# A change to a kernel

A Trainium2 kernel in raw Bass. Each change is traced through the code before it is run; then its result is given, and at the end why.

## The kernel

This version passes the check below. Parts that the changes do not touch are left out, as marked.

~~~python
import math
from contextlib import ExitStack
import concourse.bass as bass
from concourse import mybir
ALU = mybir.AluOpType
ACT = mybir.ActivationFunctionType
AX = mybir.AxisListType
F32 = mybir.dt.float32
BF16 = mybir.dt.bfloat16
I32 = mybir.dt.int32
U32 = mybir.dt.uint32
P = 128
HEADS, HD = 16, 8
EX = 2 * HD
HALF = HEADS // 2
LN_EPS, L2_EPS = 1e-5, 1e-12
PARTS = 3
Q_PART = (0, 0, 0, 1, 1, 2)
K_PART = (0, 1, 2, 0, 1, 0)
Q_PART = (0, 0, 0, 1, 1, 2)
K_PART = (0, 1, 2, 0, 1, 0)
ROWS = len(Q_PART) * EX
SHIFT_ROWS = ROWS + PARTS
def decoder_layer(nc, t, out):
    B, S, D = t["x"].shape
    KEYS = t["ctx_1024"].shape[1]
    EXPERTS, _, FF3 = t["expert_w"].shape
    FF = FF3 // 3
    SF = t["shared_gateT"].shape[1]
    CH = SF // P
    TOK = B * S
    JP = 4
    NG = B // JP
    GT = JP * S
# ... lines 35 to 41 stand in the diff
    ROW = D + 4
    assert S == D == P and FF == P and HEADS * HD == D and GT == 512
    SCORE_SCALE = float(D) ** -0.5
    UNITS = ((0, 6), (6, 11), (11, 16))
    with ExitStack() as ctx:
        def sb(name, shape, dt=F32):
            return ctx.enter_context(nc.sbuf_tensor(name, shape, dt))
        def arena(name, size):
            start = nc.sbuf_base
            ctx.enter_context(nc.sbuf_tensor(name, [P, size // 4], F32))
            def phase():
                at = [start]
                def place(n, shape, dt=F32):
                    tile = nc.alloc_sbuf_tensor_at(n, shape, dt, offset=at[0])
                    words = 1
                    for d in shape[1:]:
                        words *= d
                    at[0] += -(-words * mybir.dt.size(dt) // 32) * 32
                    assert at[0] <= start + size, (n, at[0] - start)
                    return tile
                return place
            return phase
        def sem(name):
            return ctx.enter_context(nc.semaphore(name))
        bank = [ctx.enter_context(nc.psum_tensor(f"bank{i}", [P, 512], F32)) for i in range(8)]
        qparts = nc.dram_tensor("qparts", (NG, PARTS, EX, HEADS, GT), BF16).ap()
        kparts = nc.dram_tensor("kparts", (NG, PARTS, EX, HEADS, JK), BF16).ap()
        sorted_in = nc.dram_tensor("sorted_in", (SLOTS, ROW), F32).ap()
        routed = nc.dram_tensor("routed", (TOK + SLOTS, D), F32).ap()
        ident = sb("ident_s", [P, P])
        ident_b = sb("ident_b", [P, P], BF16)
        headmask = sb("headmask_s", [P, P])
        signs = sb("signs_s", [P, 2, P])
        signcol = sb("signcol_s", [P, 1])
        before_f = sb("before_f", [P, P])
        before = sb("before_b", [P, P], BF16)
        ones_b = sb("ones_b", [P, P], BF16)
        expert_no = sb("expert_no", [P, EXPERTS])
        tile_no = sb("tile_no", [P, TILES])
        token_no = sb("token_no", [P, B], I32)
        slot_no = sb("slot_no_s", [P, TILES], I32)
        wqkv = sb("wqkv", [P, 3 * D])
        bqkv = sb("bqkv", [P, 3 * D])
        wo = sb("wo", [P, D])
        bo = sb("bo", [P, D])
        m_col = sb("m_col", [P, 1])
        inv_scale = sb("inv_scale", [P, 4])
        map_w = sb("map_w", [P, 2, P])
        map_b = sb("map_b", [P, 2])
        fcw = sb("fcw", [P, 2, D])
        fcb = sb("fcb", [P, D])
        rw = sb("rw", [P, EXPERTS])
        sg = sb("sg", [P, SF])
        su = sb("su", [P, SF])
        sd = sb("sd", [P, CH, D])
        eps = sb("eps", [P, 1])
# ... lines 98 to 103 stand in the diff
        mv = sb("mv", [P, B, 2])
        std = sb("std", [P, B])
        rstd = sb("rstd", [P, B])
        xn = [sb(f"xn{i}", [P, JP, D]) for i in range(2)]
        s = {}
        for n in ("const_in", "weights_in", "fill_set", "filled", "cast", "map_ready", "esc", "esc_dve",
                  "inv_ready", "stat1", "mean1", "std1", "rstd1", "bias1", "xn1", "xT1p", "xT1", "qkvp", "qkv1",
                  "sq1", "ss1", "nrm1", "nmax1", "rn1", "qkn1", "qTp", "qT1", "kvp", "mt1", "mwp", "mw1", "yp",
# ... lines 112 to 125 stand in the diff
        k_sent = [[sem(f"k_sent{par}_{hf}") for hf in range(2)] for par in range(2)]
        t_in = [sem(f"t_in{i}") for i in range(RING)]
        t_out = [sem(f"t_out{i}") for i in range(RING)]
        y_in = [sem(f"y_in{i}") for i in range(NG // 2)]
        def seqs(tile, g, n=JP):
            return tile[:, bass.ds(g * n, n)]
        def is_first(g):
            return isinstance(g, int) and g == 0
        def wait_on_copy(v, semaphore, value):
            v.wait_ge(semaphore, value)
            v.tensor_copy(carrier[:], eps[:])
        CONSTS = [(ident, "ident"), (headmask, "headmask"), (signs, "signs"), (signcol, "signcol"),
                  (before_f, "before"), (expert_no, "expert_no"), (tile_no, "tile_no"), (token_no, "token_no"), (slot_no, "slot_no"),
                  (map_w, "fm_wT"), (map_b[:, 0:1], "fm_b"), (m_col, "m_col"),
                  (wqkv[:, 0:D], "L0_attn_Wq"), (wqkv[:, D:2 * D], "L0_attn_Wk"), (wqkv[:, 2 * D:3 * D], "L0_attn_Wv"),
                  (wo, "L0_attn_Wo")]
        ROWS_BCAST = [(bqkv[:, 0:D], "L0_attn_bq"), (bqkv[:, D:2 * D], "L0_attn_bk"),
                      (bqkv[:, 2 * D:3 * D], "L0_attn_bv"), (bo[:], "L0_attn_bo"), (fcb[:], "L0_xattn_fc_b")]
        LATE = [(fcw, "fc_wT"), (rw, "router_wT"), (sg, "shared_gateT"), (su, "shared_upT"), (sd, "shared_downT")]
        def ap_of(a):
            return a if isinstance(a, bass.AP) else a[:]
        def sp_phase0(sp):
            sp.dma_start(xs[:, 0:JP], x_seq(0)).then_inc(x_in[0], 16)
            for dst, name in CONSTS:
                sp.dma_start(ap_of(dst), t[name]).then_inc(s["const_in"], 16)
            for dst, name in ROWS_BCAST:
                sp.dma_start(dst, t[name].rearrange("(o f) -> o f", o=1).broadcast_to([P, D])).then_inc(s["const_in"], 16)
        N_CONST = 16 * (len(CONSTS) + len(ROWS_BCAST))
        def dve_phase0(v):
            v.memset(eps[:], LN_EPS)
            v.memset(ones_b[:], 1.0)
            v.memset(vals[:], 1.0).then_inc(s["set"], 1)
            v.wait_ge(s["const_in"], N_CONST)
            v.tensor_copy(ident_b[:], ident[:]).then_inc(s["cast"], 1)
            v.tensor_copy(before[:], before_f[:]).then_inc(s["cast"], 1)
            v.tensor_tensor(map_w[:], map_w[:], signs[:], ALU.mult).then_inc(s["map_ready"], 1)
            v.tensor_tensor(map_b[:, 1:2], map_b[:, 0:1], signcol[:], ALU.mult).then_inc(s["map_ready"], 1)
            v.wait_ge(s["esc"], 1)
            v.tensor_scalar(inv_scale[:, 1:2], inv_scale[:, 0:1], 1.0, None, ALU.add).then_inc(s["esc_dve"], 1)
            v.wait_ge(s["esc_dve"], 1)
            v.reciprocal(inv_scale[:, 2:3], inv_scale[:, 1:2]).then_inc(s["esc_dve"], 1)
        def act_phase0(a):
            a.wait_ge(s["const_in"], N_CONST)
            a.activation(inv_scale[:, 0:1], m_col[:], ACT.Exp, scale=-1.0).then_inc(s["esc"], 1)
            a.wait_ge(s["esc_dve"], 2)
# ... lines 171 to 176 stand in the diff
        sb1 = early()
        ln_stats = [sb1(f"ln_stats{k}", [P, JP, 6]) for k in range(2)]
        ln_mv = [sb1(f"ln_mv{k}", [P, JP, 2]) for k in range(2)]
        ln_std = [sb1(f"ln_std{k}", [P, JP]) for k in range(2)]
        ln_rstd = [sb1(f"ln_rstd{k}", [P, JP]) for k in range(2)]
        ln_bias = [sb1(f"ln_bias{k}", [P, JP]) for k in range(2)]
        xnT = [sb1(f"xnT{i}", [P, GT]) for i in range(2)]
        sq = sb1("sq", [P, JP, 2 * D])
        ss = sb1("ss", [P, JP * 2 * HEADS])
        nrm = sb1("nrm", [P, JP * 2 * HEADS])
        rn = sb1("rn", [P, JP * 2 * HEADS])
        qT = sb1("qT", [P, GT])
        mt = sb1("mt", [P, GT])
        mw = sb1("mw", [P, GT])
        xn2 = [sb1(f"xn2_{i}", [P, JP, D]) for i in range(2)]
        def sp_phase1(sp):
            sp.dma_start(seqs(xs, 1), x_seq(1)).then_inc(x_in[1], 16)
            with sp.Fori(1, NG // 2) as g2:
                for par in range(2):
                    sp.wait_ge(x_in[par], g2 * 16)
                    sp.dma_start(seqs(xs, g2 * 2 + par), x_seq(g2 * 2 + par)).then_inc(x_in[par], 16)
        def loop1(eng, step):
            def group(g2, k):
                if isinstance(g2, int):
                    g = g2 * 2 + k
                    return (g, g % 2, g // 2) if 0 <= g < NG else None
                return (g2 * 2 + k, k % 2, g2 + k // 2)
            def at(g2, k):
                step(group(g2, k + 3), group(g2, k + 2), group(g2, k + 1), group(g2, k))
            for i in range(-3, 0):
                at(0, i)
            with eng.Fori(0, NG // 2 - 2) as g2:
                at(g2, 0)
                at(g2, 1)
            for i in range(NG - 4, NG):
                at(0, i)
        def x_of(g, j):
            return xs[:, bass.ds(g * JP + j, 1)].rearrange("p o f -> p (o f)")
        def dve_phase1(v):
# ... lines 216 to 229 left out
            def step(first, front, middle, back):
# ... lines 231 to 234 left out
                if middle:
                    g, par, _ = middle
# ... lines 237 to 245 left out
                if back:
                    g, par, _ = back
# ... lines 248 to 254 left out
                if front:
                    g, par, _ = front
# ... lines 257 to 259 left out
                if middle:
                    g, par, _ = middle
# ... lines 262 to 268 left out
        def act_phase1(a):
# ... lines 270 to 277 left out
            def step(first, front, middle, back):
                if middle:
                    g, par, _ = middle
                    a.wait_ge(s["qkv1"], g * JP + JP)
                    a.activation(sq[:], qkv[par][:, :, 0:2 * D], ACT.Square).then_inc(s["sq1"], 1)
                if front:
                    g, par, _ = front
# ... lines 285 to 291 left out
                if first:
                    g, par, _ = first
                    normalise(g, 0, "bias1", xn[par], "xn1")
                if back:
                    g, par, _ = back
# ... lines 297 to 302 left out
                if back:
                    g = back[0]
                    a.wait_ge(s["xT2p"], g + 1)
                    a.copy(xT[:, bass.ds(g * GT, GT)], bank[7][:]).then_inc(s["xT2"], 1)
# ... lines 307 to 310 left out
            a.wait_ge(s["set"], 1)
            loop1(a, step)
        def pool_phase1(p):
            def step(first, front, middle, back):
                if middle:
                    g, par, _ = middle
                    p.wait_ge(s["rn1"], g + 1)
                    for j in range(JP):
                        qk = qkv[par][:, j, 0:2 * D].rearrange("p (h d) -> p h d", d=HD)
                        r = rn[:, j * 2 * HEADS:(j + 1) * 2 * HEADS].rearrange("p (h o) -> p h o", o=1).broadcast_to([P, 2 * HEADS, HD])
# ... lines 321 to 328 left out
        def pe_phase1(pe):
            def keep_streaming(n):
                for _ in range(n):
                    pe.matmul(bank[0][:, 0:3 * D], ident[:], wqkv[:], start=True, stop=True)
            def step(first, front, middle, back):
# ... lines 334 to 341 left out
                if front:
                    g, par, _ = front
                    pe.wait_ge(s["xn1"], g + 1)
                    for j in range(JP):
                        i = pe.transpose(bank[0][:, j * P:(j + 1) * P], xn[par][:, j], ident[:])
# ... lines 347 to 353 left out
                if middle:
                    g, par, _ = middle
                    keep_streaming(2)
                    for j in range(JP):
                        pe.wait_ge(s["qkn1"], g * JP + (j + 1))
                        i = pe.transpose(bank[5][:, j * P:(j + 1) * P], qkv[par][:, j, 0:D], ident[:])
# ... lines 360 to 364 left out
                if back:
                    g, par, _ = back
                    keep_streaming(3)
                    pe.wait_ge(s["xn2"], g + 1)
                    for j in range(JP):
                        i = pe.transpose(bank[7][:, j * P:(j + 1) * P], xn2[par][:, j], ident[:])
# ... lines 371 to 380 left out
        ctxT = sb2("ctxT_s", [P, JK])
        qf = [[qkv[par][:].rearrange("p j f -> p (j f)")[:, hf * GT:(hf + 1) * GT] for hf in range(2)] for par in range(2)]
        kf = [[sb2(f"kf{par}_{hf}", [P, JK])[:] for hf in range(2)] for par in range(2)]
        qpart = [[sb2(f"qpart{par}_{hf}", [P, PARTS, GT], BF16) for hf in range(2)] for par in range(2)]
        kpart = [[sb2(f"kpart{par}_{hf}", [P, PARTS, JK], BF16) for hf in range(2)] for par in range(2)]
        res_q = [sb2(f"res_q{hf}", [P, GT]) for hf in range(2)]
        res_k = [sb2(f"res_k{hf}", [P, JK]) for hf in range(2)]
        def loop2(eng, body):
            for par in range(2):
                body(par, par, 0)
            with eng.Fori(1, NG // 2) as g2:
                for par in range(2):
                    body(g2 * 2 + par, par, g2)
        def sp_phase2(sp):
# ... lines 395 to 412 left out
            for g in range(NG):
                if g < NG - 2:
# ... lines 415 to 424 left out
        def all_sent(eng, n):
            for par in range(2):
                for hf in range(2):
                    eng.wait_ge(q_sent[par][hf], n * 16)
                    eng.wait_ge(k_sent[par][hf], n * 16)
        def pe_phase2(pe):
            def body(g, par, g2):
                first = is_first(g)
                pe.wait_ge(c_in[par], g2 * 16 + 16)
                for j in range(JP):
                    i = pe.transpose(bank[0][:, j * KEYS:(j + 1) * KEYS], ctx_s[par][:, j], ident[0:KEYS, 0:KEYS])
# ... lines 436 to 439 left out
                for hf in range(2):
                    pe.matmul(bank[1 + hf][:, 0:JK], map_w[:, hf], ctxT[:], start=True, stop=True).then_inc(s["zkp"], 1)
                if not first:
                    pe.wait_ge(s["qhi"], g * 2)
                for hf in range(2):
                    pe.matmul(bank[3 + hf][:], map_w[:, hf], xT[:, bass.ds(g * GT, GT)],
# ... lines 446 to 449 left out
                for hf in range(2):
                    for j in range(JP):
                        i = pe.transpose(bank[5 + j // 2][0:KEYS, (j % 2) * 2 * P + hf * P:(j % 2) * 2 * P + (hf + 1) * P],
                                         kf[par][hf][:, j * KEYS:(j + 1) * KEYS], ident[:])
                i.then_inc(s["vp"], 1)
            pe.wait_ge(s["xT2"], NG)
            loop2(pe, body)
        def act_phase2(a):
# ... lines 458 to 465 left out
            def body(g, par, g2):
                a.wait_ge(s["ctxTp"], g + 1)
                a.copy(ctxT[:], bank[0][:, 0:JK]).then_inc(s["ctxT"], 1)
                for hf in range(2):
                    features(g, par, g2, hf, bank[1 + hf][:, 0:JK], kf[par][hf], kpart[par][hf],
                             "zkp", "kf", "khi", "klo", k_sent[par][hf])
                for hf in range(2):
                    features(g, par, g2, hf, bank[3 + hf][:], qf[par][hf], qpart[par][hf],
                             "zqp", "qf", "qhi", "qlo", q_sent[par][hf])
                a.wait_ge(s["vp"], g + 1)
                for jj in range(2):
                    a.copy(vals[:, bass.ds(g * JP + 2 * jj, 2), :, 0:EX],
                           bank[5 + jj][0:KEYS].rearrange("p (j e h) -> p j h e", j=2, e=EX)).then_inc(s["v_ready"], 1)
            a.wait_ge(s["map_ready"], 2)
            loop2(a, body)
        def dve_phase2(v):
            def body(g, par, g2):
                if not is_first(g):
                    v.wait_ge(s["qlo"], g * 2)
                for hf in range(2):
                    v.wait_ge(s["qhi"], g * 2 + (hf + 1))
                    v.tensor_tensor(res_q[hf][:], qf[par][hf], qpart[par][hf][:, 0], ALU.subtract).then_inc(s["qres"], 1)
                for hf in range(2):
                    v.wait_ge(s["qres"], g * 2 + (hf + 1))
                    v.tensor_copy(qpart[par][hf][:, 1], res_q[hf][:]).then_inc(s["qmid"], 1)
                for hf in range(2):
                    v.wait_ge(s["qmid"], g * 2 + (hf + 1))
                    v.tensor_tensor(qpart[par][hf][:, 2], res_q[hf][:], qpart[par][hf][:, 1], ALU.subtract).then_inc(s["qlo"], 1)
            loop2(v, body)
        def pool_phase2(p):
            def body(g, par, g2):
                if not is_first(g):
                    p.wait_ge(s["klo"], g * 2)
                for hf in range(2):
                    p.wait_ge(s["khi"], g * 2 + (hf + 1))
                    p.tensor_tensor(res_k[hf][:], kf[par][hf], kpart[par][hf][:, 0], ALU.subtract).then_inc(s["kres"], 1)
                for hf in range(2):
                    p.wait_ge(s["kres"], g * 2 + (hf + 1))
                    p.tensor_tensor(kpart[par][hf][:, 1], res_k[hf][:], eps_p[:].broadcast_to([P, JK]), ALU.add).then_inc(s["kmid"], 1)
# ... lines 505 to 522 stand in the diff
        mpart = sb3("mpart", [P, JA, PARTS + 1, HEADS], BF16)
        mT = [sb3(f"mT{i}", [P, S], BF16) for i in range(2)]
        prob = [sb3(f"prob{i}", [KEYS, 4, S]) for i in range(PROBS)]
        avs = sb3("avs_s", [P, 512])
        rden = sb3("rden_s", [P, HEADS])
# ... lines 528 to 546 stand in the diff
                    r, c = home(g, j)
                    sp.dma_start(qst[r][ROWS:SHIFT_ROWS, :, c * S:(c + 1) * S], mT[g % 2][at:at + PARTS * HEADS]).then_inc(m_in[r], 16)
        AV_BANK = (4, 5)
        FC, MT = slice(2 * P, 3 * P), slice(3 * P, 3 * P + S // 2)
        STEPS = 4 * B
        def pe_phase3(pe):
            def scores(b, u):
                r, c = home(b // JA, b % JA)
                h0, h1 = UNITS[u]
                n = b * len(UNITS) + u
# ... lines 557 to 563 stand in the diff
                    i = pe.matmul(bank[n % 2][:, (h - h0) * KEYS:(h - h0 + 1) * KEYS],
                                  qst[r][0:ROWS, h, c * S:(c + 1) * S], kst[r][0:ROWS, h, c * KEYS:(c + 1) * KEYS],
                                  start=True, stop=True)
                i.then_inc(s["ap"], 1)
            def turn_shift(g):
# ... lines 569 to 576 stand in the diff
                b, u = n // 4, n % 4
# ... lines 578 to 585 stand in the diff
                for c in range(4):
                    h = 4 * u + c
                    i = pe.matmul(bank[2 + n % 2][0:KEYS, c * S:(c + 1) * S],
                                  kst[r][0:SHIFT_ROWS, h, t * KEYS:(t + 1) * KEYS],
                                  qst[r][0:SHIFT_ROWS, h, t * S:(t + 1) * S], start=True, stop=True)
                i.then_inc(s["bp"], 1)
            def attend(n):
                b, u = n // 4, n % 4
                pe.wait_ge(s["expd"], n + 1)
                if u == 0 and b >= 2:
                    pe.wait_ge(s["avs"], b - 1)
                for c in range(4):
                    i = pe.matmul(bank[AV_BANK[b % 2]][32 * c:32 * c + EX + 1, u * P:(u + 1) * P],
                                  vals[:, b, 4 * u + c], prob[n % PROBS][:, c], start=True, stop=True)
                i.then_inc(s["avp"], 1)
            def turn_values(b):
                pe.wait_ge(s["avs"], b + 1)
                if b > 0:
                    pe.wait_ge(s["avn"], b)
                for u in range(4):
                    i = pe.transpose(bank[6][:, u * P:(u + 1) * P], avs[:, u * P:(u + 1) * P], ident[:])
                i.then_inc(s["tavp"], 1)
            def turn_back(b):
# ... lines 609 to 615 stand in the diff
            def project(b):
                pe.wait_ge(s["t2"], b + 1)
# ... lines 618 to 643 stand in the diff
                    turn_values(b - 1)
                if u == 3 and b >= 2:
                    project(b - 2)
            for k in range(4):
                attend(4 * (B - 1) + k)
            turn_back(B - 2)
            project(B - 2)
            turn_values(B - 1)
            turn_back(B - 1)
            project(B - 1)
        def dve_phase3(v):
            def maxima(b, u):
                h0, h1 = UNITS[u]
                n = b * len(UNITS) + u
                v.wait_ge(s["ap"], n + 1)
                v.tensor_reduce(mx[:, b % JA, h0:h1], bank[n % 2][:, 0:(h1 - h0) * KEYS].rearrange("p (h k) -> p h k", k=KEYS),
                                AX.X, ALU.max, negate=True).then_inc(s["amax"], 1)
            def parts(g):
                v.wait_ge(s["amax"], (g + 1) * (3 * JA))
                if g > 0:
                    v.wait_ge(s["mTp"], g)
                v.tensor_copy(mpart[:, :, 0], mx[:]).then_inc(s["mhi"], 1)
                v.wait_ge(s["mhi"], g + 1)
                v.tensor_tensor(mres[:], mx[:], mpart[:, :, 0], ALU.subtract).then_inc(s["mres"], 1)
                v.wait_ge(s["mres"], g + 1)
                v.tensor_copy(mpart[:, :, 1], mres[:]).then_inc(s["mmid"], 1)
                v.wait_ge(s["mmid"], g + 1)
                v.tensor_tensor(mpart[:, :, 2], mres[:], mpart[:, :, 1], ALU.subtract).then_inc(s["mlo"], 1)
            def divide(b):
                v.wait_ge(s["tavp"], b + 1)
                if b > 0:
                    v.wait_ge(s["x2"], b)
                av = bank[6][:].rearrange("p (h w) -> p h w", w=32)
                v.reciprocal(rden[:], av[:, :, EX:EX + 1].rearrange("p h o -> p (h o)")).then_inc(s["rden"], 1)
                v.wait_ge(s["rden"], b + 1)
                if b > 0:
                    v.wait_ge(s["t2p"], b)
                v.tensor_tensor(avn[:], av[:, :, 0:EX], rden[:].rearrange("p (h o) -> p h o", o=1).broadcast_to([P, HEADS, EX]),
                                ALU.mult).then_inc(s["avn"], 1)
            def add_attention(b):
                v.wait_ge(s["xb2"], b + 1)
                v.wait_ge(s["fcp"], b + 1)
                v.tensor_tensor(xs[:, b], bank[7][:, FC], xs[:, b], ALU.add).then_inc(s["x2"], 1)
# ... lines 687 to 703 stand in the diff
                    divide(b - 1)
                if b >= 2:
                    statistics(b - 2)
            add_attention(B - 2)
            divide(B - 1)
            statistics(B - 2)
            add_attention(B - 1)
            wait_on_copy(v, s["x2"], B)
            statistics(B - 1)
        def act_phase3(a):
            def copy_shift(g):
                a.wait_ge(s["mTp"], g + 1)
                if g >= 2:
                    a.wait_ge(m_in[home(g - 2, 0)[0]], shifts(g - 2))
                a.copy(mT[g % 2][:], bank[7][:, MT].bitcast(BF16)).then_inc(s["mT"], 1)
            def exponentials(n):
                a.wait_ge(s["bp"], n + 1)
                if n >= PROBS:
                    a.wait_ge(s["avp"], n - PROBS + 1)
                a.activation(prob[n % PROBS][:].rearrange("p c t -> p (c t)"), bank[2 + n % 2][0:KEYS], ACT.Exp,
                             scale=SCORE_SCALE).then_inc(s["expd"], 1)
            def copy_values(b):
                a.wait_ge(s["avp"], 4 * b + 4)
                if b > 0:
                    a.wait_ge(s["tavp"], b)
                a.copy(avs[:], bank[AV_BANK[b % 2]][:]).then_inc(s["avs"], 1)
            def copy_back(b):
                a.wait_ge(s["t2p"], b + 1)
# ... lines 732 to 743 stand in the diff
                    copy_back(b - 2)
            copy_values(B - 1)
            copy_back(B - 2)
            copy_back(B - 1)
        def pool_phase3(p):
            def add_bias(b):
                p.tensor_tensor(xs[:, b], xs[:, b], fcb[:], ALU.add).then_inc(s["xb2"], 1)
            p.wait_ge(s["xn2"], NG)
            for b in range(JA):
# ... lines 753 to 768 stand in the diff
        N_LG = B * EXPERTS
        h_rows = sb4("h_rows", [P, B, ROW])
        lgT = [sb4(f"lgT{i}", [EXPERTS, GT]) for i in range(2)]
        lg = sb4("lg_s", [P, N_LG])
        best = sb4("best", [P, B])
        wrk = sb4("wrk", [P, N_LG])
        low = sb4("low", [P, B])
        oh = sb4("oh_s", [P, N_LG])
        oh_b = sb4("oh_b", [P, N_LG], BF16)
        tot = sb4("tot", [P, N_LG])
        cum = sb4("cum", [P, N_LG])
        onesf = sb4("onesf", [P, N_LG])
        cnt = sb4("cnt", [P, EXPERTS])
        cnt_i = sb4("cnt_i", [P, EXPERTS], I32)
        tiles_f = sb4("tiles_f", [P, EXPERTS])
        tile_end = sb4("tile_end", [P, EXPERTS])
        adj = sb4("adj", [P, EXPERTS])
        esc = sb4("esc_s", [P, B])
        score = sb4("score_s", [P, B])
        posf = sb4("posf", [P, B])
        pos = sb4("pos_s", [P, B], I32)
        owner_w = sb4("owner_w", [P, TILES, EXPERTS])
        owner_f = sb4("owner_f", [P, TILES])
        owner = sb4("owner", [P, TILES], I32)
        s_g = [sb4(f"s_g{i}", [P, GT]) for i in range(2)]
        act = [sb4(f"act{i}", [P, GT]) for i in range(CH)]
        sb5 = early()
        t_row = [sb5(f"t_row{i}", [P, ROW]) for i in range(RING)]
        t_w = [sb5(f"t_w{i}", [P, FF3]) for i in range(RING)]
        t_hT = [sb5(f"t_hT{i}", [P, P]) for i in range(2)]
        t_sg = [sb5(f"t_sg{i}", [P, P]) for i in range(2)]
        t_act = [sb5(f"t_act{i}", [P, P]) for i in range(2)]
        t_no = [sb5(f"t_no{i}", [P, 1], I32) for i in range(RING)]
        t_y = [sb5(f"t_y{i}", [P, D]) for i in range(RING)]
        y_back = [sb4(f"y_back{i}", [P, 2 * JP, D]) for i in range(NG // 2)]
# ... lines 804 to 807 left out
        def dve_phase4(v):
# ... lines 809 to 820 left out
            v.wait_ge(s["stat3"], B)
            for b in range(B):
                i = v.bn_aggr(mv[:, b], stats3[:, b])
            i.then_inc(s["mean3"], 1)
            v.wait_ge(s["std3"], 1)
            step(v.reciprocal(rstd[:], std[:]))
            for g in range(NG):
# ... lines 828 to 834 left out
            v.wait_ge(s["lgtp"], NG)
# ... lines 836 to 919 left out
            for g in range(NG):
                if g == 0:
                    v.wait_ge(s["x3"], NG)
# ... lines 923 to 929 left out
        ALONE = NG - 2
        PACE = TILES // ((NG - ALONE) * CH)
# ... lines 932 to 944 left out
        def mixed(n, at):
            return n // PACE if n % PACE == at else None
        def act_phase4(a):
            a.wait_ge(s["mean3"], 1)
            a.activation(std[:], mv[:, :, 1], ACT.Sqrt, bias=eps[:]).then_inc(s["std3"], 1)
            for i in range(NG + 1):
                if i < NG:
                    a.wait_ge(s["hTp"], i + 1)
                    a.copy(xT[:, i * GT:(i + 1) * GT], bank[i % 2][:]).then_inc(s["hT"], 1)
# ... lines 954 to 960 left out
            def shared(g, par):
                for c in range(CH):
# ... lines 963 to 966 left out
                    if isinstance(g, int):
                        n = g * CH + c
                        if n == 1:
                            a.wait_ge(s["sc_ready"], 1)
                            a.wait_ge(s["h_kept"], NG)
# ... lines 972 to 1004 left out
        def pool_phase4(p):
            p.wait_ge(s["x2"], B)
# ... lines 1007 to 1009 left out
            for g in range(NG):
# ... lines 1011 to 1014 left out
            p.wait_ge(s["filled"], 16)
# ... lines 1016 to 1023 left out
        def pe_phase4(pe):
            for i in range(NG + 2):
                if i < NG:
# ... lines 1027 to 1029 left out
                    for j in range(JP):
                        m = pe.transpose(bank[i % 2][:, j * P:(j + 1) * P], xn[i % 2][:, j], ident[:])
                    m.then_inc(s["hTp"], 1)
                if 1 <= i <= NG:
                    pe.wait_ge(s["hT"], i)
                    pe.matmul(bank[BK_LOGITS[i % 2]][0:EXPERTS], rw[:], xT[:, (i - 1) * GT:i * GT], start=True, stop=True).then_inc(s["lgp"], 1)
                if i >= 2:
                    pe.wait_ge(s["lgT"], i - 1)
                    for j in range(JP):
                        b = (i - 2) * JP + j
                        m = pe.transpose(bank[BK_LG][:, b * EXPERTS:(b + 1) * EXPERTS], lgT[i % 2][:, j * P:(j + 1) * P], ident[0:EXPERTS, 0:EXPERTS])
# ... lines 1041 to 1048 left out
            def shared(g, par):
                first = is_first(g)
                for c in range(CH):
                    if not (first and c < 2):
                        pe.wait_ge(s["act"], g * CH + (c - 1))
                    pe.matmul(bank[BK_GATE[c % 2]][:], sg[:, c * P:(c + 1) * P], xT[:, bass.ds(g * GT, GT)], start=True, stop=True)
                    pe.matmul(bank[BK_UP[c % 2]][:], su[:, c * P:(c + 1) * P], xT[:, bass.ds(g * GT, GT)],
# ... lines 1056 to 1066 left out
            def mixed_gate(m):
                pe.wait_ge(s["act"], ALONE * CH + m)
                g = ALONE + m // CH
                pe.matmul(bank[MIX_GATE][:], sg[:, (m % CH) * P:(m % CH + 1) * P], xT[:, g * GT:(g + 1) * GT], start=True, stop=True)
            def mixed_up(m):
                g = ALONE + m // CH
                pe.matmul(bank[MIX_UP][:], su[:, (m % CH) * P:(m % CH + 1) * P], xT[:, g * GT:(g + 1) * GT],
# ... lines 1074 to 1084 left out
            def turn(n, r, k):
# ... lines 1086 to 1088 left out
                i = pe.transpose(bank[TILE_TURN][:, 0:P], t_row[r][:, 0:D], ident[:])
# ... lines 1090 to 1115 left out
            turn(0, 0, 0)
            gate_up(0, 0)
            turn(1, 1, 0)
            loop_tiles(body)
        def sp_phase4(sp):
            def load_ring(n0, again):
                expert = [sp.value_load(owner[0:1, bass.ds(n0 + r, 1)], min_val=0, max_val=EXPERTS - 1) for r in range(RING)]
                for r in range(RING):
                    if again:
                        sp.wait_ge(s["tyd"], n0 + (r + 1 - RING))
                    sp.dma_start(t_w[r][:], t["expert_w"][bass.ds(expert[r], 1)].rearrange("o h f -> (o h) f")).then_inc(t_in[r], 16)
            sp.wait_ge(s["etile"], 1)
            load_ring(0, False)
            for k in range(1, TILES // RING):
                load_ring(k * RING, True)
            for r in range(RING):
                sp.wait_ge(t_out[r], TILES // RING * 16)
            for g in range(NG):
                if g % 2 == 0:
                    sp.dma_start(y_back[g // 2][:], routed[g * GT:(g + 2) * GT].rearrange("(j p) f -> p j f", p=P)).then_inc(y_in[g // 2], 16)
            for g in range(NG):
                store(sp, g)
            sp.wait_ge(s["res_out"], NG * 16)
        def store(sp, g):
            sp.wait_ge(s["res_add"], g + 1)
            sp.dma_start(out[g * JP:(g + 1) * JP].rearrange("b p f -> p b f"), xs[:, g * JP:(g + 1) * JP]).then_inc(s["res_out"], 16)
        fill = late()("fill", [P, TILES, ROW])
        def sp_fill(sp):
            sp.wait_ge(s["fill_set"], 2)
            sp.dma_start(sorted_in.rearrange("(p j) r -> p j r", p=P), fill[:]).then_inc(s["filled"], 16)
            for dst, name in LATE:
                sp.dma_start(ap_of(dst), t[name]).then_inc(s["weights_in"], 16)
        def pool_fill(p):
            p.memset(eps_p[:], 0.0)
            p.memset(fill[:], 0.0).then_inc(s["fill_set"], 1)
# ... lines 1151 to 1156 stand in the diff
            sp_phase0(sp)
            sp_phase1(sp)
            sp_fill(sp)
            sp_phase2(sp)
            sp_phase3(sp)
            sp_phase4(sp)
        @block.gpsimd
        def _(p):
            pool_fill(p)
            pool_phase1(p)
            pool_phase2(p)
            pool_phase3(p)
            pool_phase4(p)
        @block.tensor
        def _(pe):
            pe_phase1(pe)
            pe_phase2(pe)
            pe_phase3(pe)
            pe_phase4(pe)
        @block.vector
        def _(v):
            dve_phase0(v)
            dve_phase1(v)
            dve_phase2(v)
            dve_phase3(v)
            dve_phase4(v)
        @block.scalar
        def _(a):
            act_phase0(a)
            act_phase1(a)
            act_phase2(a)
            act_phase3(a)
            act_phase4(a)
def kernel(**inputs):
    import numpy as np
    import concourse.bacc as bacc
    from concourse.bass_utils import run_bass_kernel_spmd
    x = np.ascontiguousarray(inputs["x"])
    B, S, D = x.shape
    experts = inputs["L0_ffn_router_w"].shape[0]
    tiles = B * S // P + experts
# ... lines 1198 to 1203 left out
    arrays["fm_wT"] = np.tile(np.repeat(fm_w.T, HEADS, axis=1), (HEADS, 2)).reshape(P, 2, P)
    arrays["fm_b"] = np.repeat(np.asarray(inputs["L0_xattn_fm_b"]), HEADS).reshape(P, 1)
# ... lines 1206 to 1214 left out
    arrays["ident"] = np.eye(P, dtype=f32)
    arrays["headmask"] = (r[:, None] // HD == r[None, :] // HD).astype(f32)
    arrays["signs"] = np.stack([np.where(r[:, None] // HD == r[None, :] % HEADS, sign, 0) for sign in (1, -1)], axis=1).astype(f32)
# ... lines 1218 to 1222 left out
    arrays["slot_no"] = (B * S + np.arange(P * tiles).reshape(P, tiles)).astype(np.int32)
# ... lines 1224 to 1229 left out
    out = nc.dram_tensor("out_x", (B, S, D), F32, kind="ExternalOutput").ap()
# ... lines 1231 to 1233 left out
~~~

## The check

Each version is built for the chip and then run in the instruction-level simulator with its race detector on. The run must end, and the outputs must be finite and agree with the reference within bounds. A version can fail by a data race, a semaphore race, a deadlock, NaN or inf, wrong values, a read of memory that it has not written, or a refusal by the build. The simulator fills memory that was never written with NaN and refuses most reads of bytes that still belong to an earlier tile. The race detector takes semaphore waits and drains, with what follows from them, as order. Queue order serves between TensorE's matmuls and transposes, except in the row-tile case below; on another engine it does not order a compute instruction's write after an earlier compute instruction's read, whatever the distance. It also counts as data races, when nothing orders them, two engines on one PSUM bank and 32-partition quadrant, reads included; two matmuls from different row tiles of one tiling mode into one bank and quadrant; and two Pool instructions in which different Q7 cores both read or both write the same 16 partitions, the cores being counted from each operand's start partition. A wait on an engine's compute instruction covers its earlier compute instructions. Most reads of SBUF or PSUM bytes last written under another tensor's name are refused, padding included.

## Change 1, to the kernel above

~~~diff
--- before.py
+++ after.py
@@ -35,7 +35,8 @@
     JK = JP * KEYS
     JA = 2
     NA = B // JA
-    NBUF = 3
+    NBUF = 4
+    AHEAD = 6
     RING = 8
     TILES = TOK // P + EXPERTS
     SLOTS = TILES * P
@@ -98,6 +99,7 @@
         eps_p = sb("eps_p", [P, 1])
         carrier = sb("carrier", [P, 1])
         xs = sb("xs", [P, B, D])
+        xT_at = nc.sbuf_base
         xT = sb("xT", [P, TOK])
         vals = sb("vals", [KEYS, B, HEADS, EX + 1])
         stats3 = sb("stats3", [P, B, 6])
@@ -112,14 +114,14 @@
                   "xb1", "x1", "stat2", "mean2", "std2", "rstd2", "bias2", "xn2", "xT2p", "xT2", "zqp", "qf", "qhi",
                   "qres", "qmid", "qlo", "ctxTp", "ctxT", "zkp", "kf", "khi", "kres", "kmid", "klo", "vp", "v_ready",
                   "ap", "amax", "mhi", "mres", "mmid", "mlo", "mTp", "mT", "bp", "expd", "avp", "avs",
-                  "ones_rows", "set", "tavp", "rden", "avn", "t2p", "t2", "fcp", "x2", "stat3", "mean3",
+                  "ones_rows", "ones_in", "set", "tavp", "rden", "avn", "t2p", "t2", "fcp", "x2", "stat3", "mean3",
                   "xb2", "std3", "xn3", "h_kept", "hTp", "hT", "lgp", "lgT", "lgtp", "lg", "r_step", "oh", "rankp",
                   "escore", "sc_ready", "pos", "rows", "scat", "etile", "gup", "silu", "act", "downp", "x3", "tTp",
                   "tT", "tgup", "tsilu", "tact", "tyd", "ty", "res_add", "res_out"):
             s[n] = sem(n)
         x_in = [sem(f"x_in{i}") for i in range(2)]
         c_in = [sem(f"c_in{i}") for i in range(2)]
-        parts_in = [sem(f"parts_in{i}") for i in range(NBUF)]
+        parts_in = [sem(f"parts_in{k}") for k in range(2)]
         early_in = [sem(f"early_in{i}") for i in range(2)]
         m_in = [sem(f"m_in{i}") for i in range(NBUF)]
         q_sent = [[sem(f"q_sent{par}_{hf}") for hf in range(2)] for par in range(2)]
@@ -171,6 +173,7 @@
             a.activation(inv_scale[:, 3:4], inv_scale[:, 2:3], ACT.Exp, scale=-math.log(float(S))).then_inc(s["inv_ready"], 1)
         def x_seq(g):
             return t["x"][bass.ds(g * JP, JP)].rearrange("b p f -> p b f")
+        qkv_at = nc.sbuf_base
         qkv = [sb(f"qkv{i}", [P, JP, 3 * D]) for i in range(2)]
         ctx_s = [sb(f"ctx{i}", [KEYS, JP, D]) for i in range(2)]
         early = arena("early", 32768)
@@ -505,18 +508,14 @@
                 for hf in range(2):
                     p.wait_ge(s["kmid"], g * 2 + (hf + 1))
                     p.tensor_tensor(kpart[par][hf][:, 2], res_k[hf][:], kpart[par][hf][:, 1], ALU.subtract).then_inc(s["klo"], 1)
-            p.wait_ge(s["filled"], 16)
-            p.memset(mpart[:], 0.0).then_inc(s["ones_rows"], 1)
-            for k in range(NBUF - 1):
-                p.wait_ge(s["ones_rows"], k + 1)
-                p.memset(kst[k][ROWS:SHIFT_ROWS], 1.0).then_inc(s["ones_rows"], 1)
-            p.wait_ge(s["ones_rows"], NBUF)
             loop2(p, body)
         late = arena("late", 72704)
         sb3 = late()
         stage = [sb3, sb3, early()]
         qst = [place(f"qst{i}", [SHIFT_ROWS, HEADS, GT], BF16) for i, place in enumerate(stage)]
         kst = [place(f"kst{i}", [SHIFT_ROWS, HEADS, JK], BF16) for i, place in enumerate(stage)]
+        qst.append(nc.alloc_sbuf_tensor_at("qst3", [SHIFT_ROWS, HEADS, GT], BF16, offset=xT_at))
+        kst.append(nc.alloc_sbuf_tensor_at("kst3", [SHIFT_ROWS, HEADS, JK], BF16, offset=qkv_at))
         PROBS = 6
         mx = sb3("mx", [P, JA, HEADS])
         mres = sb3("mres_s", [P, JA, HEADS])
@@ -528,19 +527,26 @@
         avn = sb3("avn_s", [P, HEADS, EX])
         avnT = sb3("avnT", [P, 2 * P])
         LOADS = 16 * (len(Q_PART) + len(K_PART))
+        HALF_LOADS = LOADS // 2
         def home(g, j):
             return g // 2 % NBUF, (g % 2) * JA + j
         def loads(g):
-            return ((g // 2 - 2) // NBUF + 1) * LOADS
+            return (g // 2 - 1) * HALF_LOADS
         def shifts(g):
             return ((g // 2 // NBUF) * 2 + g % 2 + 1) * (16 * JA)
         def load(eng, group, i):
             r = group % NBUF
-            landed = early_in[group] if group < 2 else parts_in[r]
+            landed = early_in[group] if group < 2 else parts_in[i % 2]
             eng.dma_start(qst[r][i:ROWS:len(Q_PART)], qparts[group, Q_PART[i]]).then_inc(landed, 16)
             eng.dma_start(kst[r][i:ROWS:len(K_PART)], kparts[group, K_PART[i]]).then_inc(landed, 16)
         def sp_phase3(sp):
             for g in range(NA):
+                if g == 1:
+                    all_sent(sp, NG // 2)
+                    sp.wait_ge(s["vp"], NG)
+                    sp.wait_ge(s["ones_rows"], 3)
+                    for k in range(2, NBUF):
+                        sp.dma_start(kst[k][ROWS:SHIFT_ROWS], kst[0][ROWS:SHIFT_ROWS]).then_inc(s["ones_in"], 16)
                 sp.wait_ge(s["mT"], g + 1)
                 for j in range(JA):
                     at = j * (PARTS + 1) * HEADS
@@ -557,7 +563,8 @@
                 if u == 0 and b % JP == 0 and b < 2 * JP:
                     pe.wait_ge(early_in[b // JP], LOADS)
                 if u == 0 and b % JP == 0 and b >= 2 * JP:
-                    pe.wait_ge(parts_in[r], loads(b // JA))
+                    for k in range(2):
+                        pe.wait_ge(parts_in[k], loads(b // JA))
                 if n >= 2:
                     pe.wait_ge(s["amax"], n - 1)
                 for h in range(h0, h1):
@@ -569,8 +576,9 @@
                 pe.wait_ge(s["mlo"], g + 1)
                 if g > 0:
                     pe.wait_ge(s["mT"], g)
-                if 2 * g - 5 >= 0:
-                    pe.wait_ge(s["x2"], 2 * g - 4)
+                b = g * JA + JA - AHEAD
+                if b >= 3:
+                    pe.wait_ge(s["x2"], b - 2)
                 pe.transpose(bank[7][:, MT].bitcast(BF16), mpart[:].rearrange("p j a h -> p (j a h)"),
                              ident_b[:]).then_inc(s["mTp"], 1)
             def shifted(n):
@@ -578,8 +586,8 @@
                 g = b // JA
                 r, t = home(g, b % JA)
                 if u == 0 and b % JA == 0:
-                    if g == 2 * (NBUF - 1):
-                        pe.wait_ge(s["ones_rows"], 1 + NBUF)
+                    if g == 4:
+                        pe.wait_ge(s["ones_in"], 32)
                     pe.wait_ge(m_in[r], shifts(g))
                 if n >= 2:
                     pe.wait_ge(s["expd"], n - 1)
@@ -609,7 +617,7 @@
                 pe.wait_ge(s["avn"], b + 1)
                 if b > 0:
                     pe.wait_ge(s["x2"], b)
-                pe.wait_ge(s["mT"], min((b + 2) // JA + 2, NA))
+                pe.wait_ge(s["mT"], min((b + 2 + AHEAD) // JA, NA))
                 for k in range(2):
                     i = pe.transpose(bank[7][:, k * P:(k + 1) * P], avn[:, k * HALF:(k + 1) * HALF].rearrange("p h e -> p (h e)"), ident[:])
                 i.then_inc(s["t2p"], 1)
@@ -618,26 +626,24 @@
                 for k in range(2):
                     i = pe.matmul(bank[7][:, FC], avnT[:, k * P:(k + 1) * P], fcw[:, k], start=(k == 0), stop=(k == 1))
                 i.then_inc(s["fcp"], 1)
-            pe.wait_ge(s["ones_rows"], NBUF)
+            pe.wait_ge(s["ones_rows"], 3)
             pe.wait_ge(s["weights_in"], 16 * len(LATE))
             pe.wait_ge(s["v_ready"], 2 * NG)
-            for b in range(JP):
+            for b in range(AHEAD):
                 for u in range(len(UNITS)):
                     scores(b, u)
-                if b == 2:
-                    turn_shift(0)
-            for _ in range(8):
-                pe.matmul(bank[AV_BANK[0]][:, 0:2 * P], ident[:], fcw[:].rearrange("p k f -> p (k f)"), start=True, stop=True)
+                if b >= JA and b % JA == 0:
+                    turn_shift(b // JA - 1)
             for n in range(STEPS):
                 b, u = n // 4, n % 4
                 shifted(n)
                 if u == 1 and b >= 1:
                     for k in range(4):
                         attend(4 * (b - 1) + k)
-                if u != 1 and b + JP < B:
-                    scores(b + JP, (0, None, 1, 2)[u])
-                if u == 0 and b % JA == 0 and b // JA + 1 < NA:
-                    turn_shift(b // JA + 1)
+                if u != 1 and b + AHEAD < B:
+                    scores(b + AHEAD, (0, None, 1, 2)[u])
+                if u == 0 and b % JA == 0 and (b + AHEAD) // JA - 1 < NA:
+                    turn_shift((b + AHEAD) // JA - 1)
                 if u == 2 and b >= 2:
                     turn_back(b - 2)
                 if u == 3 and b >= 1:
@@ -687,17 +693,17 @@
             def statistics(b):
                 v.bn_stats(stats3[:, b], xs[:, b]).then_inc(s["stat3"], 1)
             v.wait_ge(s["ones_rows"], 1)
-            for b in range(JP):
+            for b in range(AHEAD):
                 for u in range(len(UNITS)):
                     maxima(b, u)
                 if b % JA == JA - 1:
                     parts(b // JA)
             for b in range(B):
                 for u in range(len(UNITS)):
-                    if b + JP < B:
-                        maxima(b + JP, u)
-                if b % JA == JA - 1 and b + JP < B:
-                    parts((b + JP) // JA)
+                    if b + AHEAD < B:
+                        maxima(b + AHEAD, u)
+                if b % JA == JA - 1 and b + AHEAD < B:
+                    parts((b + AHEAD) // JA)
                 if b >= 2:
                     add_attention(b - 2)
                 if b >= 1:
@@ -732,12 +738,13 @@
                 if b > 0:
                     a.wait_ge(s["fcp"], b)
                 a.copy(avnT[:], bank[7][:, 0:2 * P]).then_inc(s["t2"], 1)
-            copy_shift(0)
+            for g in range(AHEAD // JA - 1):
+                copy_shift(g)
             for n in range(STEPS):
                 b, u = n // 4, n % 4
                 exponentials(n)
-                if u == 0 and b % JA == 0 and b // JA + 1 < NA:
-                    copy_shift(b // JA + 1)
+                if u == 0 and b % JA == 0 and (b + AHEAD) // JA - 1 < NA:
+                    copy_shift((b + AHEAD) // JA - 1)
                 if u == 1 and b >= 1:
                     copy_values(b - 1)
                 if u == 2 and b >= 2:
@@ -753,16 +760,15 @@
                 add_bias(b)
             all_sent(p, NG // 2)
             p.wait_ge(s["vp"], NG)
-            p.wait_ge(s["xb2"], JA)
-            p.memset(kst[NBUF - 1][ROWS:SHIFT_ROWS], 1.0).then_inc(s["ones_rows"], 1)
-            p.wait_ge(s["ones_rows"], 1 + NBUF)
             for group in range(2, NG):
                 if group >= NBUF:
-                    p.wait_ge(s["bp"], (group - 2) * (2 * 4 * JA))
+                    p.wait_ge(s["bp"], (group - NBUF + 1) * (4 * JP))
                 for i in range(len(Q_PART)):
+                    if group > 2 or i >= 2:
+                        p.wait_ge(parts_in[i % 2], (group - 2) * HALF_LOADS + 32 * (i // 2))
                     load(p, group, i)
-                for b in range((group - 2) * JP + JA, min((group - 1) * JP + JA, B)):
-                    add_bias(b)
+                    if i < JP:
+                        add_bias((group - 2) * JP + JA + i)
             for b in range((NG - 2) * JP + JA, B):
                 add_bias(b)
         sb4 = late()
@@ -1151,6 +1157,11 @@
             p.wait_ge(s["const_in"], N_CONST)
             p.wait_ge(s["fill_set"], 1)
             p.tensor_copy(fill[:, :, D:D + 1].bitcast(I32).rearrange("p j o -> p (j o)"), slot_no[:]).then_inc(s["fill_set"], 1)
+            p.memset(mpart[:], 0.0).then_inc(s["ones_rows"], 1)
+            for k in range(2):
+                p.wait_ge(s["ones_rows"], k + 1)
+                p.memset(kst[k][ROWS:SHIFT_ROWS], 1.0).then_inc(s["ones_rows"], 1)
+            p.wait_ge(s["ones_rows"], 3)
         block = ctx.enter_context(nc.Block())
         @block.sync
         def _(sp):
~~~

### Trace

1. Hunks in order.
 - Constants: `NBUF` 3→4, `AHEAD = 6`.
 - `xT_at` and `qkv_at` record addresses. `qst3` is placed over `xT`, and `kst3` over `qkv`.
 - Semaphores: `ones_in` is new. `parts_in` becomes two semaphores chosen by `i % 2`. `m_in` becomes four.
 - The memsets of `mpart` and of the ones rows of `kst[0]` and `kst[1]` move from `pool_phase2` to `pool_fill`.
 - `sp_phase3` at g == 1 waits, then copies the ones rows into `kst[2]` and `kst[3]` by DMA.
 - PE: scores run 6 sequences ahead instead of 4. `turn_shift`, `turn_back` and the ones waits are re-indexed, and the 8 filler matmuls go.
 - DVE: maxima and parts run 6 ahead.
 - ACT: `copy_shift(0)` and `copy_shift(1)` run before the loop, then `copy_shift((b + AHEAD) // JA - 1)`.
 - Pool: loads are paced by `parts_in`, and `add_bias` is interleaved.

2. Sizes. The value of B is not printed. The assertions give GT = 512, and `qst` takes 16·512·2 = 16384 bytes per partition. `xT` takes B·128·4, which is 16384 for B = 32; that value also fits the arenas. `qkv` is 2·6144 = 12288 bytes. With KEYS = 64, `kst3` takes 8192. Both overlays then stay inside their hosts, on the assumption B = 32, so NG = 8 and NA = 16.

3. Does the early memset in `pool_fill` hit `fill`? `fill` starts at byte 0 of `late`. With 40 tiles of 132 words it takes 21120 bytes. `sb3` places `qst0` and `qst1` (0..32768), `kst0` and `kst1` (32768..49152), then `mpart` past 49152. No overlap exists at these sizes. `kst` rows start at partition 96, so the Q7 cores differ from those of `mpart`'s memset; `p.wait_ge(s["ones_rows"], k + 1)` separates them. Readers wait for 1 (DVE) or 3 (PE, SP).

4. Are the old users of `xT` and `qkv` finished before `qst3` and `kst3` are written? Pool calls `all_sent` and waits `vp` before any load. SP does the same at g == 1, before the ones rows. `qf` lives in `qkv`; its DVE read signals `qres`, then `qmid`, then `qlo`. The send lines and the q-matmul's increment are left out; the send of finished parts must follow `qlo`. In phase 4 ACT rewrites `xT` only after `hTp`, which PE signals after its phase 3 matmuls, and a wait covers the earlier ones. These overlays look ordered.

5. Ones rows of `kst[2]` and `kst[3]`: two DMAs add 16 each to `ones_in`, and PE waits for 32 at g == 4, the first use of slot 2. Slot 3 comes later on the same PE queue. Only the full total is awaited, so no partial count is met.

6. `parts_in`: `HALF_LOADS` = 96. Group 2, i = 0 and 1 start freely; i = 2 waits `parts_in[0]` ≥ 32; group 3, i = 0 waits 96; the last group (7) i = 5 waits 5·96 + 64 = 544 on `parts_in[1]`. Each semaphore therefore has one load of 32 in flight. PE's `loads(4)` = 96 cannot be helped by group 3, because Pool has itself waited for 96 first. Reuse: group 4 waits `bp` ≥ 16, so sequences 0..3 are done. That closes.

7. `m_in` next. SP runs, for each g, `sp.wait_ge(s["mT"], g + 1)` and then two DMAs with `.then_inc(m_in[r], 16)`. `home` gives r = g // 2 % 4, so g = 0 and g = 1 both add 32 to `m_in[0]`. PE waits `pe.wait_ge(m_in[r], shifts(g))`: 32 for g = 0, 64 for g = 1. Can g = 1's increments arrive before the wait for 32 is met?

8. Before the change, ACT did `copy_shift(0)`, then `exponentials(0)`, then `copy_shift(1)`. `exponentials(0)` waits `bp` ≥ 1, which PE signals after its wait for 32 on `m_in[0]`. So `mT` = 2, and with it SP's second pair of DMAs, came after that wait. The order was carried by the position of the calls.

9. Now ACT runs `for g in range(AHEAD // JA - 1): copy_shift(g)`, that is g = 0 and 1, with no exponential between. In `copy_shift(1)` the `m_in` wait applies only for g >= 2. It needs `mTp` ≥ 2. PE gives that in the prefix: `turn_shift(0)` at b = 2 and `turn_shift(1)` at b = 4, all before `shifted(0)`. `turn_shift(1)` waits `mlo` ≥ 2 and `mT` ≥ 1; `parts(1)` on DVE waits `mTp` ≥ 1. None of these waits on g = 0's DMAs.

10. Does the new SP block at g == 1 close it? It waits `q_sent`, `k_sent`, `vp` and `ones_rows`, none tied to `m_in[0]`. The ones DMAs are issued and not awaited there. So g = 0 and g = 1 can have four DMAs in flight on `m_in[0]`. The Trainium skill's DMA page says completion is not FIFO per issuing engine, and that two DMAs in flight on one semaphore can satisfy a wait before the earlier has landed. PE's wait for 32 can thus be met by g = 1's increments while row 96..98 data for sequences 0 or 1 is missing.

11. A middle trip repeats it. g = 2 and 3 share `m_in[1]`. `copy_shift(2)` comes at b = 0 and `copy_shift(3)` at b = 2; the latter waits `m_in[0]` ≥ 64 for g = 1, not for g = 2. PE's wait for g = 2 comes at b = 4. Again nothing orders g = 3's increments after that wait. `copy_shift(2)`'s own wait of 32 on `m_in[0]` is ambiguous too. At the tail, g = 14 and 15 are issued around b = 10·… corrected: (b + 6)/2 − 1 = 15 gives b = 26, while PE waits g = 14 at b = 28; the same gap.

12. Other places. `mT[g % 2]` reuse still has a wait for g − 2. `turn_shift`'s `x2` wait at b = 4 in the loop (g = 4) asks for 2, since 2·4 + 2 − 6 − 2 = 2; project(1) and add_attention(1) run by b = 3, so no cycle. `turn_back(0)` asks `mT` ≥ 4 and `copy_shift(3)` precedes `copy_back(0)` within b = 2, so it is reachable. Bank 7's columns are thus serialised.

13. Weighing: the overlays and load pacing seem ordered. The lost order between PE's `m_in` wait and the second pair of increments holds from the first pair on, whatever the schedule. A semaphore race is forecast; stale shift rows would be a data race following from the same gap.

Verdict before the run: it fails with a semaphore race (chance of passing: 10 in 100).

### Result

The version failed with a semaphore race.

~~~text
SemaphoreRace: PE (I-2346) waits for semaphore $223 m_in0 >= 32, which can be met by SP (I-368) (incremented it to 16), SP (I-369) (incremented it to 32) and also by SP (I-383) (incremented it to 48), SP (I-384) (incremented it to 64): on hardware the wait may pass after either.
~~~

## Trying a fix

Steps 7 to 11 found it: I-368 and I-369 are g = 0's pair on `m_in0`, I-383 and I-384 g = 1's, and PE's I-2346 waits for 32. The pairs need different semaphores; `g % NBUF` separates them without adding any.

~~~diff
--- before.py
+++ after.py
@@ -534,5 +534,5 @@
             return (g // 2 - 1) * HALF_LOADS
         def shifts(g):
-            return ((g // 2 // NBUF) * 2 + g % 2 + 1) * (16 * JA)
+            return (g // NBUF + 1) * (16 * JA)
         def load(eng, group, i):
             r = group % NBUF
@@ -552,5 +552,5 @@
                     at = j * (PARTS + 1) * HEADS
                     r, c = home(g, j)
-                    sp.dma_start(qst[r][ROWS:SHIFT_ROWS, :, c * S:(c + 1) * S], mT[g % 2][at:at + PARTS * HEADS]).then_inc(m_in[r], 16)
+                    sp.dma_start(qst[r][ROWS:SHIFT_ROWS, :, c * S:(c + 1) * S], mT[g % 2][at:at + PARTS * HEADS]).then_inc(m_in[g % NBUF], 16)
         AV_BANK = (4, 5)
         FC, MT = slice(2 * P, 3 * P), slice(3 * P, 3 * P + S // 2)
@@ -589,5 +589,5 @@
                     if g == 4:
                         pe.wait_ge(s["ones_in"], 32)
-                    pe.wait_ge(m_in[r], shifts(g))
+                    pe.wait_ge(m_in[g % NBUF], shifts(g))
                 if n >= 2:
                     pe.wait_ge(s["expd"], n - 1)
@@ -721,5 +721,5 @@
                 a.wait_ge(s["mTp"], g + 1)
                 if g >= 2:
-                    a.wait_ge(m_in[home(g - 2, 0)[0]], shifts(g - 2))
+                    a.wait_ge(m_in[(g - 2) % NBUF], shifts(g - 2))
                 a.copy(mT[g % 2][:], bank[7][:, MT].bitcast(BF16)).then_inc(s["mT"], 1)
             def exponentials(n):
~~~

The next user of a semaphore is g + 4. Its `copy_shift` follows `exponentials(8 * g + 16)`, whose `bp` count comes after PE's wait for g, and ACT's own wait for g precedes it too. All waits and increments use the same index, and no space is added. The remaining risk is a second fault that the first hid, perhaps in left-out lines that relied on the removed `filled` wait. Chance of passing: 77 in 100.

The patched version passed the check.

The run confirms that indexing by `g % NBUF` closes the semaphore race, with no second fault found; the patched version was not run on a chip. The four edits depend on one another, and none ran alone. Different semaphores were not strictly needed: a wait by SP for g's full count before it issues g + 1's pair would also order the increments, at the price of an added wait (not run). The patch cures the fault, adds no wait and keeps the six-sequence lead, the four slots and the four `m_in` semaphores. The forecast's worry about the `filled` wait was a guess at left-out lines, and the check raised nothing there.

## Why change 1 failed

The deciding rule is the message's, and the Trainium skill's DMA page supports it: engines finish independently, and two DMAs in flight on one semaphore can meet a wait before the earlier has landed. Before the change, `exponentials(8 * g)` ran ahead of `copy_shift(g + 1)`, and its `bp` wait could be met only after PE's `m_in` wait for g. A chip could read stale shift rows too (not run).

The trace in hindsight. The forecast of a semaphore race was right. Steps 8 and 9 decided it: the intervening `exponentials(0)` is gone from between the first two copies, and nothing else holds g = 1's DMAs until PE's wait for g = 0 or until g = 0's pair has landed. Step 10 rightly finds no closing wait in the new SP block, and step 11 rightly finds the same gap in later pairs. The sizes in steps 2 and 3 rest on assumed B = 32, KEYS = 64 and 40 tiles, and step 4 rests partly on left-out send lines. The patched version's pass answers, for the checker, the open doubts about the overlays and the load pacing.

To carry over. When a copy or load is moved earlier, check for each wait on a DMA semaphore that every increment it does not count is ordered after that wait or after the increments it counts, since the old call order may have been the only thing ensuring it.
